# A change to a kernel

A Trainium2 kernel in Tile for eight cores. Each change is traced through the code before it is run; then its result is given, and at the end why.

## The inputs

From the reference program:

~~~python
kernel_name = 'mk_flamingo_gated_d1_seqx_r8_89dc6f'
~~~

The reference program's inputs, by name, type and shape, before any split over the cores:

~~~text
x: bfloat16 [8, 100, 256]
ctx_2048: bfloat16 [8, 1444, 256]
g_xattn: bfloat16 [1]
g_ffn: bfloat16 [1]
L0_xattn_Wq: bfloat16 [256, 2048]
L0_xattn_Wk: bfloat16 [256, 2048]
L0_xattn_Wv: bfloat16 [256, 2048]
L0_xattn_Wo: bfloat16 [2048, 256]
L0_ffn_gate_w: bfloat16 [64, 256]
L0_ffn_w_gate: bfloat16 [64, 176, 256]
L0_ffn_w_up: bfloat16 [64, 176, 256]
L0_ffn_w_down: bfloat16 [64, 256, 176]
L0_ffn_sh_gate: bfloat16 [352, 256]
L0_ffn_sh_up: bfloat16 [352, 256]
L0_ffn_sh_down: bfloat16 [256, 352]
~~~

## The kernel

This version passes the check below.

~~~python
import concourse.bass as bass
import concourse.tile as tile
from concourse import mybir
from concourse.masks import make_identity
F32 = mybir.dt.float32
BF16 = mybir.dt.bfloat16
ACT = mybir.ActivationFunctionType
ALU = mybir.AluOpType
AX = mybir.AxisListType
CORES = ("core_a", "core_b", "hbm")
S, D, NK, H, HD = 100, 256, 1444, 16, 128
E, F, EL, FS = 64, 176, 8, 352
CAP = 150
KT = 12
KLAST = NK - 11 * 128
GH = 4
GN = GH * S
FT = EL * F // 128
LO, HI = 1e-18, 1e18
SPLIT = ((0, 64), (64, 36))
def input_shard_spec():
    return {
        "x": (CORES, None, None),
        "ctx_2048": (CORES, None, None),
        "L0_ffn_w_gate": (CORES, None, None),
        "L0_ffn_w_up": (CORES, None, None),
        "L0_ffn_w_down": (CORES, None, None),
    }
def kernel(tc, ins, outs):
    nc = tc.nc
    out = outs[0]
    with (
        tc.sbuf_pool(name="big", bufs=1) as big,
        tc.sbuf_pool(name="work", bufs=2) as work,
        tc.psum_pool(name="ps_s", bufs=4) as ps_s,
        tc.psum_pool(name="ps_o", bufs=1) as ps_o,
        tc.psum_pool(name="ps_m", bufs=2) as ps_m,
    ):
        x_sb = big.tile([S, D], BF16, name="x_sb")
        ctx = big.tile([128, KT, D], BF16, name="ctx")
        ctx_d = ins["ctx_2048"][0]
        wq = [big.tile([128, 2, 512], BF16, name=f"wq{g}") for g in range(4)]
        wk = [big.tile([128, 2, 512], BF16, name=f"wk{g}") for g in range(4)]
        wv = big.tile([128, 2, H * HD], BF16, name="wv")
        wo = big.tile([128, H, D], BF16, name="wo")
        wq_d = ins["L0_xattn_Wq"][:, :].rearrange("(k p) n -> p k n", p=128)
        wk_d = ins["L0_xattn_Wk"][:, :].rearrange("(k p) n -> p k n", p=128)
        wv_d = ins["L0_xattn_Wv"][:, :].rearrange("(k p) n -> p k n", p=128)
        wo_d = ins["L0_xattn_Wo"][:, :].rearrange("(h p) n -> p h n", p=128)
        def cols(g):
            return slice(g * 512, (g + 1) * 512)
        def ctx_load(eng, a, b):
            eng.dma_start(ctx[:, a:b, :], ctx_d[a * 128 : b * 128, :].rearrange("(k p) d -> p k d", p=128))
        ones = big.tile([128, 512], BF16, name="ones")
        nc.vector.memset(ones[:], 1.0)
        nc.vector.memset(ctx[32:64, 11, :], 0.0)
        nc.vector.memset(ctx[64:128, 11, :], 0.0)
        nc.sync.dma_start(x_sb[:], ins["x"][0])
        nc.scalar.dma_start(wk[0][:], wk_d[:, :, cols(0)])
        nc.sync.dma_start(wq[0][:], wq_d[:, :, cols(0)])
        ctx_load(nc.scalar, 0, 4)
        ctx_load(nc.sync, 4, 8)
        ctx_load(nc.sync, 8, 11)
        nc.sync.dma_start(ctx[0:KLAST, 11, :], ctx_d[11 * 128 : NK, :])
        for g in range(1, 4):
            nc.sync.dma_start(wk[g][:], wk_d[:, :, cols(g)])
            nc.sync.dma_start(wq[g][:], wq_d[:, :, cols(g)])
            if g == 1:
                gsc = big.tile([128, 2], BF16, name="gsc")
                nc.sync.dma_start(gsc[:, 0:1], ins["g_xattn"][:].unsqueeze(0).to_broadcast([128, 1]))
                nc.sync.dma_start(gsc[:, 1:2], ins["g_ffn"][:].unsqueeze(0).to_broadcast([128, 1]))
                nc.sync.dma_start(wv[:, :, 0:1024], wv_d[:, :, 0:1024])
                nc.sync.dma_start(wo[:, 0:8, :], wo_d[:, 0:8, :])
        nc.sync.dma_start(wv[:, :, 1024:2048], wv_d[:, :, 1024:2048])
        nc.sync.dma_start(wo[:, 8:16, :], wo_d[:, 8:16, :])
        gw = big.tile([E, D], BF16, name="gw")
        nc.sync.dma_start(gw[:], ins["L0_ffn_gate_w"][:, :])
        wg = big.tile([128, FT, D], BF16, name="wg")
        wu = big.tile([128, FT, D], BF16, name="wu")
        wd = big.tile([128, 2, EL * F], BF16, name="wd")
        nc.sync.dma_start(
            wg[:], ins["L0_ffn_w_gate"][:, :, :].rearrange("e f d -> (e f) d").rearrange("(p t) d -> p t d", t=FT)
        )
        nc.sync.dma_start(
            wu[:], ins["L0_ffn_w_up"][:, :, :].rearrange("e f d -> (e f) d").rearrange("(p t) d -> p t d", t=FT)
        )
        for m in range(2):
            nc.sync.dma_start(
                wd[:, m, :].rearrange("p (e f) -> p e f", e=EL),
                ins["L0_ffn_w_down"][:, m * 128 : (m + 1) * 128, :].rearrange("e p f -> p e f"),
            )
        shg = big.tile([128, 3, D], BF16, name="shg")
        shu = big.tile([128, 3, D], BF16, name="shu")
        shd = big.tile([128, 2, FS], BF16, name="shd")
        for t, nm in ((shg, "L0_ffn_sh_gate"), (shu, "L0_ffn_sh_up")):
            nc.sync.dma_start(t[:, 0:2, :], ins[nm][0:256, :].rearrange("(k p) d -> p k d", p=128))
            nc.sync.dma_start(t[0:96, 2, :], ins[nm][256:352, :])
        nc.sync.dma_start(shd[:], ins["L0_ffn_sh_down"][:, :].rearrange("(k p) f -> p k f", p=128))
        mhalf = big.tile([S, 1], F32, name="mhalf")
        nc.gpsimd.memset(mhalf[:], -0.5)
        idf = big.tile([128, 128], F32, name="idf")
        make_identity(nc, idf[:])
        idb = big.tile([128, 128], BF16, name="idb")
        nc.vector.tensor_copy(idb[:], idf[:])
        onef = big.tile([128, 1], F32, name="onef")
        nc.vector.memset(onef[:], 1.0)
        pre = big.tile([1, 1], F32, name="pre")
        nc.scalar.activation(pre[:], onef[0:1, :], ACT.Exp)
        ctxT = big.tile([128, 2, KT * 128], BF16, name="ctxT")
        qkT = big.tile([128, 2, H * S], BF16, name="qkT")
        wgT = big.tile([128, 2, EL * F], BF16, name="wgT")
        wuT = big.tile([128, 2, EL * F], BF16, name="wuT")
        wdT = big.tile([128, FT, D], BF16, name="wdT")
        shgT = big.tile([128, 2, FS], BF16, name="shgT")
        shuT = big.tile([128, 2, FS], BF16, name="shuT")
        shdT = big.tile([128, 3, D], BF16, name="shdT")
        gwT = big.tile([128, 2, E], F32, name="gwT")
        xT_all = [big.tile([128, 8, 2 * n], BF16, name=f"xT_all{i}") for i, (_, n) in enumerate(SPLIT)]
        w_all = big.tile([EL, 8, 2 * S], BF16, name="w_all")
        y_all = [big.tile([128, 8, 2 * n], BF16, name=f"y_all{i}") for i, (_, n) in enumerate(SPLIT)]
        fin_all = big.tile([S, 8, D], BF16, name="fin_all")
        xT_own = [big.tile([128, 2 * n], BF16, name=f"xT_own{i}") for i, (_, n) in enumerate(SPLIT)]
        wT_own = big.tile([E, 2 * S], BF16, name="wT_own")
        y_own = [big.tile([128, 8, 2 * n], BF16, name=f"y_own{i}") for i, (_, n) in enumerate(SPLIT)]
        fin_own = big.tile([S, D], BF16, name="fin_own")
        x1 = big.tile([S, D], F32, name="x1")
        lall = big.tile([S, H], F32, name="lall")
        rall = big.tile([S, H], F32, name="rall")
        wba = [big.tile([128, 8 * n], BF16, name=f"wba{i}") for i, (_, n) in enumerate(SPLIT)]
        wkT = [big.tile([128, GH, D], BF16, name=f"wkT{i}") for i in range(2)]
        pbuf = [big.tile([128, KT, GN], BF16, name=f"pbuf{i}") for i in range(2)]
        def layernorm(src, dst, meanwhile=None):
            st = work.tile([S, 6], F32, name="bnst")
            mv = work.tile([S, 2], F32, name="bnmv")
            rs = work.tile([S, 1], F32, name="bnrs")
            nc.vector.bn_stats(st[:], src)
            nc.vector.bn_aggr(mv[:], st[:])
            nc.vector.tensor_scalar(rs[:], mv[:, 1:2], 1e-5, None, ALU.add)
            nc.gpsimd.tensor_tensor(rs[:], rs[:], mhalf[:], ALU.pow)
            if meanwhile:
                meanwhile()
            nc.vector.tensor_scalar(dst, src, mv[:, 0:1], rs[:], ALU.subtract, ALU.mult)
        def mtile(shape, dt, name):
            return ps_m.tile(shape, dt, name=name, tag="m")
        def stile(shape, dt, name):
            return ps_s.tile(shape, dt, name=name, tag="s")
        cc_cm = tc.collective(
            replica_groups=[list(range(8))],
            shared_outs=[xT_all[0][:], xT_all[1][:], w_all[:], y_all[0][:], y_all[1][:], fin_all[:]],
            sems=7,
        )
        cpv, cps = nc.vector.tensor_copy, nc.scalar.copy
        ORDER = {mybir.EngineType.PE, mybir.EngineType.Activation, mybir.EngineType.DVE}
        with cc_cm as cc:
            xn = big.tile([S, D], BF16, name="xn")
            layernorm(x_sb[:], xn[:])
            for p in pbuf:
                nc.gpsimd.memset(p[32:64, 11, :], 0.0)
                nc.gpsimd.memset(p[64:128, 11, :], 0.0)
            emat = big.tile([EL, 128], BF16, name="emat")
            nc.gpsimd.memset(emat[:], 1.0)
            nc.gpsimd.affine_select(
                out=emat[:], in_=emat[:], pattern=[[1, 128]], compare_op=ALU.is_ge, fill=0.0, base=0,
                channel_multiplier=-16,
            )
            nc.gpsimd.affine_select(
                out=emat[:], in_=emat[:], pattern=[[-1, 128]], compare_op=ALU.is_ge, fill=0.0, base=15,
                channel_multiplier=16,
            )
            one8 = big.tile([EL, 8], F32, name="one8")
            nc.vector.memset(one8[:], 1.0)
            tri = big.tile([S, S], BF16, name="tri")
            nc.gpsimd.memset(tri[:], 1.0)
            nc.gpsimd.affine_select(
                out=tri[:], in_=tri[:], pattern=[[1, S]], compare_op=ALU.is_ge, fill=0.0, base=0,
                channel_multiplier=-1,
            )
            tg = big.tile([128, 2], F32, name="tg")
            xnT = big.tile([128, 2, S], BF16, name="xnT")
            qT = [None] * 4
            def warm(n):
                for _ in range(n):
                    pt = stile([128, 512], F32, "pwarm")
                    nc.tensor.matmul(pt[:], ones[:, 0:128], ones[:], start=True, stop=True)
            def fill(n):
                pt = ps_o.tile([128, 512], F32, name="pfill", tag="ot0")
                for _ in range(n):
                    nc.tensor.matmul(pt[:], ones[:, 0:128], ones[:], start=True, stop=True)
            def xn_tr():
                pt = mtile([128, 2, 128], BF16, "ptx")
                for k in range(2):
                    nc.tensor.transpose(pt[:, k, 0:S], xn[:, k * 128 : (k + 1) * 128], idb[0:S, 0:S])
                cpv(xnT[:], pt[:, :, 0:S])
            def prep_w(g, cp=cpv):
                pw = mtile([128, 8, 128], BF16, "pw")
                for j in range(GH):
                    for k in range(2):
                        nc.tensor.transpose(pw[:, j * 2 + k, :], wk[g][:, k, j * HD : (j + 1) * HD], idb[:])
                cp(wkT[g % 2][:], pw[:].rearrange("p (j k) d -> p j (k d)", k=2))
            def prep_q(g):
                qT[g] = work.tile([128, GN], BF16, name="qT")
                step = 2 if g == 0 else GH
                for j0 in range(0, GH, step):
                    pq = mtile([128, GN], F32, "pq")
                    for j in range(j0, j0 + step):
                        for k in range(2):
                            nc.tensor.matmul(
                                pq[:, j * S : (j + 1) * S], wq[g][:, k, j * HD : (j + 1) * HD], xnT[:, k, :],
                                start=(k == 0), stop=(k == 1),
                            )
                    c = slice(j0 * S, (j0 + step) * S)
                    (cps if j0 else cpv)(qT[g][:, c], pq[:, c])
            def prep_k(g, k, cp=cpv):
                pk = mtile([128, GN], F32, "pk")
                for j in range(GH):
                    nc.tensor.matmul(
                        pk[:, j * S : (j + 1) * S], wkT[g % 2][:, j, k * 128 : (k + 1) * 128],
                        qT[g][:, j * S : (j + 1) * S], start=True, stop=True,
                    )
                cp(qkT[:, k, g * GN : (g + 1) * GN], pk[:])
            def ctx_tr(c, cp):
                pt = stile([128, 8, 128], BF16, "ptc")
                for j in range(4):
                    kt = c * 4 + j
                    for k in range(2):
                        nc.tensor.transpose(pt[:, k * 4 + j, :], ctx[:, kt, k * 128 : (k + 1) * 128], idb[:])
                cp(ctxT[:, :, c * 512 : (c + 1) * 512], pt[:].rearrange("p (k j) c -> p k (j c)", k=2))
            def score(g, kt):
                sc = stile([128, 512], F32, "sc")
                r = 128 if kt < 11 else KLAST
                for k in range(2):
                    nc.tensor.matmul(
                        sc[:, 0:GN], ctxT[:, k, kt * 128 : (kt + 1) * 128],
                        qkT[:, k, g * GN : (g + 1) * GN], start=(k == 0), stop=(k == 1),
                    )
                nc.scalar.activation(pbuf[g % 2][0:r, kt, :], sc[0:r, 0:GN], ACT.Exp, scale=HD**-0.5)
            ots = {}
            def pv(g, kt):
                if kt == 0:
                    ots[g] = [ps_o.tile([128, 512], F32, name=f"ot{m}") for m in range(2)]
                for m in range(2):
                    nc.tensor.matmul(
                        ots[g][m][:, 0:GN], ctx[:, kt, m * 128 : (m + 1) * 128], pbuf[g % 2][:, kt, :],
                        start=(kt == 0), stop=(kt == KT - 1),
                    )
            s6s, dgs, rls, oTs, uTs = {}, {}, {}, {}, {}
            def den_sum(g):
                p = pbuf[g % 2]
                s6 = work.tile([128, 6, GN], BF16, name="s6", bufs=1)
                nc.vector.tensor_add(s6[:], p[:, 0:6, :], p[:, 6:12, :])
                nc.vector.tensor_add(s6[:, 0:3, :], s6[:, 0:3, :], s6[:, 3:6, :])
                nc.vector.tensor_add(s6[:, 3, :], s6[:, 0, :], s6[:, 1, :])
                nc.vector.tensor_add(s6[:, 4, :], s6[:, 2, :], s6[:, 3, :])
                s6s[g] = s6
            def den_a(g):
                s6 = s6s[g]
                hs = slice(g * GH, (g + 1) * GH)
                pl = mtile([S, GH], F32, "pl")
                for j in range(GH):
                    nc.tensor.matmul(
                        pl[:, j : j + 1], s6[:, 4, j * S : (j + 1) * S], ones[:, 0:1], start=True, stop=True
                    )
                cpv(lall[:, hs], pl[:])
                nc.vector.reciprocal(rall[:, hs], lall[:, hs])
                dg = work.tile([S, GH, S], BF16, name="dg")
                nc.vector.tensor_mul(
                    dg[:], idb[0:S, 0:S].unsqueeze(1).to_broadcast([S, GH, S]),
                    rall[:, hs].unsqueeze(2).to_broadcast([S, GH, S]),
                )
                dgs[g] = dg
            def den_b(g):
                dg = dgs[g]
                pr = mtile([128, GN], F32, "pr")
                nc.tensor.matmul(
                    pr[:], ones[0:S, 0:128], dg[:].rearrange("p j q -> p (j q)"), start=True, stop=True
                )
                rls[g] = work.tile([128, GN], F32, name="rl")
                cps(rls[g][:], pr[:])
            def evict_o(g):
                oTs[g] = [work.tile([128, GN], BF16, name=f"oT{m}") for m in range(2)]
                step = 2 if g == 3 else GH
                for j0 in range(0, GH, step):
                    c = slice(j0 * S, (j0 + step) * S)
                    cpv(oTs[g][0][:, c], ots[g][0][:, c])
                    cps(oTs[g][1][:, c], ots[g][1][:, c])
            def u_mm(g):
                uTs[g] = work.tile([128, GN], BF16, name="uT")
                step = 2 if g == 3 else GH
                for j0 in range(0, GH, step):
                    pu = mtile([128, GN], F32, "pu")
                    for j in range(j0, j0 + step):
                        h = g * GH + j
                        for m in range(2):
                            nc.tensor.matmul(
                                pu[:, j * S : (j + 1) * S], wv[:, m, h * HD : (h + 1) * HD],
                                oTs[g][m][:, j * S : (j + 1) * S], start=(m == 0), stop=(m == 1),
                            )
                    c = slice(j0 * S, (j0 + step) * S)
                    nc.vector.tensor_mul(uTs[g][:, c], pu[:, c], rls[g][:, c])
            def px_mm(g):
                px = mtile([S, D], F32, "px")
                for j in range(GH):
                    nc.tensor.matmul(
                        px[:], uTs[g][:, j * S : (j + 1) * S], wo[:, g * GH + j, :],
                        start=(j == 0), stop=(j == GH - 1),
                    )
                nc.vector.scalar_tensor_tensor(
                    x1[:], px[:], tg[0:S, 0:1], x_sb[:] if g == 0 else x1[:], ALU.mult, ALU.add
                )
            def tr_gu(src, dst, t0, cp):
                n = min(4, FT - t0)
                pt = stile([128, 2, 4, 128], BF16, "ptw")
                for j in range(n):
                    for k in range(2):
                        nc.tensor.transpose(pt[:, k, j, :], src[:, t0 + j, k * 128 : (k + 1) * 128], idb[:])
                cp(
                    dst[:, :, t0 * 128 : (t0 + n) * 128],
                    pt[:].rearrange("p k j c -> p k (j c)")[:, :, 0 : n * 128],
                )
            def tr_d(t0, cp):
                n = min(4, FT - t0)
                pt = stile([128, 4, 2, 128], BF16, "ptd")
                for j in range(n):
                    for k in range(2):
                        nc.tensor.transpose(
                            pt[:, j, k, :], wd[:, k, :].rearrange("p (c t) -> p c t", t=FT)[:, :, t0 + j], idb[:]
                        )
                cp(wdT[:, t0 : t0 + n, :], pt[:, 0:n, :, :].rearrange("p j k d -> p j (k d)"))
            def tr_sh(src, dst, cp):
                pt = stile([128, 2, 512], BF16, "pts")
                for j in range(3):
                    r = 128 if j < 2 else 96
                    for k in range(2):
                        nc.tensor.transpose(
                            pt[:, k, j * 128 : j * 128 + r], src[0:r, j, k * 128 : (k + 1) * 128], idb[0:r, 0:r]
                        )
                cp(dst[:], pt[:, :, 0:FS])
            def tr_shd(cp):
                pt = stile([128, 3, 256], BF16, "pts2")
                for j in range(3):
                    r = 128 if j < 2 else 96
                    for k in range(2):
                        nc.tensor.transpose(
                            pt[0:r, j, k * 128 : (k + 1) * 128], shd[:, k, j * 128 : j * 128 + r], idb[:]
                        )
                cp(shdT[:, 0:2, :], pt[:, 0:2, :])
                cp(shdT[0:96, 2, :], pt[0:96, 2, :])
            def tr_gw(cp):
                pg = mtile([128, 2, E], BF16, "pg")
                for k in range(2):
                    nc.tensor.transpose(pg[:, k, :], gw[:, k * 128 : (k + 1) * 128], idb[0:E, 0:E])
                cp(gwT[:], pg[:])
            with tc.manual_schedule(engines=ORDER):
                warm(6)
                prep_w(0, cps)
                xn_tr()
                prep_q(0)
                ctx_tr(0, cps)
                prep_k(0, 0)
                prep_k(0, 1, cps)
                ctx_tr(1, cpv)
                for kt in range(4):
                    score(0, kt)
                prep_w(1)
                score(0, 4)
                score(0, 5)
                ctx_tr(2, cpv)
                score(0, 6)
                score(0, 7)
                prep_q(1)
                score(0, 8)
                score(0, 9)
                prep_k(1, 0)
                score(0, 10)
                score(0, 11)
                prep_k(1, 1)
                nc.scalar.activation(tg[:], gsc[:], ACT.Tanh)
                for g in range(4):
                    for i in range(6):
                        if g < 3:
                            score(g + 1, 2 * i)
                            score(g + 1, 2 * i + 1)
                        if i == 0 and g == 3:
                            tr_gw(cps)
                            tr_gu(wg, wgT, 0, cps)
                        if i == 0 and g > 0:
                            u_mm(g - 1)
                        pv(g, 2 * i)
                        pv(g, 2 * i + 1)
                        if i == 0:
                            if g < 2:
                                prep_w(g + 2)
                            den_sum(g)
                        if i == 1 and g > 0:
                            px_mm(g - 1)
                        if i == 2 and g < 2:
                            prep_q(g + 2)
                        if i == 3 and g < 2:
                            prep_k(g + 2, 0)
                        if i == 3:
                            den_a(g)
                        if i == 4:
                            if g < 2:
                                prep_k(g + 2, 1)
                            den_b(g)
                        if g == 3 and i == 5:
                            ok = work.tile([S, H], F32, name="ok")
                            cnt = work.tile([S, 1], F32, name="cnt")
                            nc.vector.tensor_scalar(ok[:], lall[:], LO, None, ALU.is_ge)
                            nc.vector.scalar_tensor_tensor(
                                ok[:], lall[:], HI, ok[:], ALU.is_le, ALU.mult, accum_out=cnt[:]
                            )
                            pc = mtile([1, 1], F32, "pc")
                            nc.tensor.matmul(pc[:], cnt[:], onef[0:S, :], start=True, stop=True)
                            flag = work.tile([1, 1], mybir.dt.int32, name="flag")
                            nc.vector.tensor_scalar(flag[:], pc[:], -1.0, float(S * H), ALU.mult, ALU.add)
                    evict_o(g)
                tr_gu(wg, wgT, 4, cps)
                u_mm(3)
                tr_gu(wg, wgT, 8, cpv)
                px_mm(3)
                tr_gu(wu, wuT, 0, cps)
                tr_gu(wu, wuT, 8, cps)
                tr_d(0, cps)
                fv = nc.values_load(flag[:], min_val=0, max_val=S * H)
                with tc.If(fv > 0):
                    cpv(x1[:], x_sb[:])
                    with tc.For_i(0, H, 1) as h:
                        srow = work.tile([S, 3, 482], F32, name="srow", bufs=1)
                        prow = work.tile([S, NK], BF16, name="prow", bufs=1)
                        mx = work.tile([S, 4], F32, name="mx")
                        for c in range(3):
                            w = 482 if c < 2 else NK - 964
                            sc = stile([128, 512], F32, "scx")
                            for k in range(2):
                                nc.tensor.matmul(
                                    sc[0:S, 0:w], qkT[:, k, bass.ds(h * S, S)],
                                    ctxT[:, k, c * 482 : c * 482 + w], start=(k == 0), stop=(k == 1),
                                )
                            cpv(srow[:, c, 0:w], sc[0:S, 0:w])
                        sflat = srow[:].rearrange("p c n -> p (c n)")[:, 0:NK]
                        nc.vector.reduce_max(mx[:, 0:1], sflat, axis=AX.X)
                        nc.vector.tensor_scalar(mx[:, 1:2], mx[:, 0:1], -(HD**-0.5), None, ALU.mult)
                        nc.scalar.activation(
                            prow[:], sflat, ACT.Exp, scale=HD**-0.5, bias=mx[:, 1:2], accum_out=mx[:, 2:3]
                        )
                        nc.vector.reciprocal(mx[:, 3:4], mx[:, 2:3])
                        px_ = pbuf[0]
                        for k0 in range(0, KT, 6):
                            pt = stile([128, 8, 128], BF16, "ptp")
                            for kt in range(k0, k0 + 6):
                                r = 128 if kt < 11 else KLAST
                                nc.tensor.transpose(
                                    pt[0:r, kt - k0, 0:S], prow[:, kt * 128 : kt * 128 + r], idb[0:S, 0:S]
                                )
                            n = 6 if k0 == 0 else 5
                            cpv(px_[:, k0 : k0 + n, 0:S], pt[:, 0:n, 0:S])
                            if n == 5:
                                cpv(px_[0:KLAST, 11, 0:S], pt[0:KLAST, 5, 0:S])
                        oT = work.tile([128, 2, S], BF16, name="oTx", bufs=1)
                        for m in range(2):
                            po = mtile([128, S], F32, "pox")
                            for kt in range(KT):
                                r = 128 if kt < 11 else KLAST
                                nc.tensor.matmul(
                                    po[:], ctx[0:r, kt, m * 128 : (m + 1) * 128], px_[0:r, kt, 0:S],
                                    start=(kt == 0), stop=(kt == KT - 1),
                                )
                            cpv(oT[:, m, :], po[:])
                        pu = mtile([128, S], F32, "pux")
                        for m in range(2):
                            nc.tensor.matmul(
                                pu[:], wv[:, m, bass.ds(h * HD, HD)], oT[:, m, :], start=(m == 0), stop=(m == 1)
                            )
                        uT = work.tile([128, S], BF16, name="uTx", bufs=1)
                        cpv(uT[:], pu[:])
                        px = mtile([S, D], F32, "pxz")
                        nc.tensor.matmul(px[:], uT[:], wo[:, bass.ds(h, 1), :], start=True, stop=True)
                        dx = work.tile([S, D], F32, name="dxx", bufs=1)
                        nc.vector.tensor_scalar(dx[:], px[:], mx[:, 3:4], tg[0:S, 0:1], ALU.mult, ALU.mult)
                        nc.vector.tensor_add(x1[:], x1[:], dx[:])
                xn2 = big.tile([S, D], F32, name="xn2")
                layernorm(x1[:], xn2[:], lambda: tr_gu(wu, wuT, 4, cpv))
                tr_sh(shg, shgT, cps)
                tr_sh(shu, shuT, cps)
                xnf = big.tile([128, 2, S], F32, name="xnf")
                pt = mtile([128, 2, 128], F32, "ptx2")
                for k in range(2):
                    nc.tensor.transpose(pt[:, k, 0:S], xn2[:, k * 128 : (k + 1) * 128], idf[0:S, 0:S])
                tr_d(4, cps)
                for hf, (t0, n) in enumerate(SPLIT):
                    cpv(xT_own[hf][:].rearrange("p (k t) -> p k t", k=2), pt[:, :, t0 : t0 + n])
                    cc.remote_dma_broadcast_einops(
                        xT_all[hf][:], xT_own[hf][:], remote_sem=cc.sems[0 if hf == 0 else 6], repeat="R p f -> S p R f"
                    )
                cpv(xnf[:], pt[:, :, 0:S])
                fill(1)
                plg = mtile([S, E], F32, "plg")
                for k in range(2):
                    nc.tensor.matmul(plg[:], xnf[:, k, :], gwT[:, k, :], start=(k == 0), stop=(k == 1))
                lg = big.tile([S, E], F32, name="lg")
                cpv(lg[:], plg[:])
                top = big.tile([S, 8], F32, name="top")
                nc.vector.max(top[:], lg[:])
                nmax = big.tile([S, 1], F32, name="nmax")
                nc.vector.tensor_scalar(nmax[:], top[:, 0:1], -1.0, None, ALU.mult)
                ex = big.tile([S, E], F32, name="ex")
                zs = big.tile([S, 1], F32, name="zs")
                nc.scalar.activation(ex[:], lg[:], ACT.Exp, bias=nmax[:], accum_out=zs[:])
                nc.scalar.activation(pre[:], onef[0:1, :], ACT.Silu)
                nc.vector.memset(top[:, 6:8], 3.0e38)
                rest = big.tile([S, E], F32, name="rest")
                nc.vector.match_replace(rest[:], top[:], lg[:], -3.0e38)
                msk = big.tile([S, E], BF16, name="msk")
                nc.vector.tensor_tensor(msk[:], rest[:], lg[:], ALU.not_equal)
                em = big.tile([S, E], F32, name="em")
                ts = big.tile([S, 1], F32, name="ts")
                nc.vector.scalar_tensor_tensor(em[:], ex[:], 1.0, msk[:], ALU.mult, ALU.mult, accum_out=ts[:])
                den = big.tile([S, 1], F32, name="den")
                nc.vector.scalar_tensor_tensor(den[:], zs[:], 1e-20, ts[:], ALU.mult, ALU.add)
                rden = big.tile([S, 1], F32, name="rden")
                nc.vector.reciprocal(rden[:], den[:])
                wgt = big.tile([S, E], F32, name="wgt")
                nc.vector.tensor_scalar(wgt[:], em[:], rden[:], 1e-30, ALU.mult, ALU.max)
                nc.vector.tensor_mul(wgt[:], wgt[:], msk[:])
                def route_send():
                    pwt = mtile([E, 256], F32, "pwt")
                    nc.tensor.transpose(pwt[:, 0:S], wgt[:], idf[0:S, 0:S])
                    nc.tensor.matmul(pwt[:, 128 : 128 + S], msk[:], tri[:], start=True, stop=True)
                    cpv(
                        wT_own[:].rearrange("e (i t) -> e i t", i=2),
                        pwt[:].rearrange("e (i t) -> e i t", i=2)[:, :, 0:S],
                    )
                    cc.remote_dma_broadcast_einops(
                        w_all[:], wT_own[:], remote_sem=cc.sems[1], rearrange="R (S e) t -> S e R t"
                    )
                hsh = big.tile([128, 3, S], BF16, name="hsh")
                psh = [ps_o.tile([128, 512], F32, name=f"psh{i}", tag=f"ot{i}") for i in range(2)]
                def pgu(j):
                    o = 0 if j < 2 else 2
                    return psh[j // 2][:, (j - o) * 2 * S : (j - o + 1) * 2 * S].rearrange("p (i t) -> p i t", i=2)
                def shared_mm(j):
                    r = 128 if j < 2 else 96
                    for i, wt in enumerate((shgT, shuT)):
                        for hf, (t0, n) in enumerate(SPLIT):
                            for k in range(2):
                                nc.tensor.matmul(
                                    pgu(j)[0:r, i, t0 : t0 + n], wt[:, k, j * 128 : j * 128 + r],
                                    xT_own[hf][:, k * n : (k + 1) * n], start=(k == 0), stop=(k == 1),
                                )
                def shared_ev(j):
                    r = 128 if j < 2 else 96
                    sg = work.tile([128, S], BF16, name="sgs")
                    nc.scalar.activation(sg[0:r, :], pgu(j)[0:r, 0, :], ACT.Silu)
                    nc.vector.tensor_mul(hsh[0:r, j, :], pgu(j)[0:r, 1, :], sg[0:r, :])
                z = big.tile([S, D], F32, name="z")
                def shared_down():
                    pz = mtile([S, D], F32, "pz")
                    for j in range(3):
                        r = 128 if j < 2 else 96
                        nc.tensor.matmul(pz[:], hsh[0:r, j, :], shdT[0:r, j, :], start=(j == 0), stop=(j == 2))
                    nc.vector.scalar_tensor_tensor(z[:], pz[:], tg[0:S, 1:2], x1[:], ALU.mult, ALU.add)
                cc.wait_inc(cc.sems[0], 16, acquire=[xT_all[0][:]])
                cc.wait_inc(cc.sems[6], 16, acquire=[xT_all[1][:]])
                cum = big.tile([EL, 8], F32, name="cum")
                thr = big.tile([EL, 8], F32, name="thr")
                wkeep = [big.tile([EL, 8, n], BF16, name=f"wkeep{i}") for i, (_, n) in enumerate(SPLIT)]
                xv = [t[:].rearrange("p r (k t) -> p r k t", k=2) for t in xT_all]
                def v(ap):
                    return ap.rearrange("p (r t) -> p r t", r=8)
                h0a = [big.tile([128, FT, 8 * n], BF16, name=f"h0a{i}") for i, (_, n) in enumerate(SPLIT)]
                gu = {}
                def gate_up(hf, ft):
                    gate_up_mm(hf, ft)
                    gate_up_ev(hf, ft)
                def gate_up_mm(hf, ft):
                    t0, n = SPLIT[hf]
                    N = 8 * n
                    fs = slice(ft * 128, (ft + 1) * 128)
                    pg_ = stile([128, 512], F32, "pg_")
                    pu_ = stile([128, 512], F32, "pu_")
                    for dst, wt in ((pg_, wgT), (pu_, wuT)):
                        for k in range(2):
                            nc.tensor.matmul(
                                v(dst[:, 0:N]), wt[:, k, fs], xv[hf][:, :, k, :],
                                start=(k == 0), stop=(k == 1),
                            )
                    gu[hf, ft] = (pg_, pu_)
                def gate_up_ev(hf, ft):
                    N = 8 * SPLIT[hf][1]
                    pg_, pu_ = gu.pop((hf, ft))
                    sg = work.tile([128, 512], BF16, name="sg", bufs=3)
                    nc.scalar.activation(sg[:, 0:N], pg_[:, 0:N], ACT.Silu)
                    nc.vector.tensor_mul(h0a[hf][:, ft, :], pu_[:, 0:N], sg[:, 0:N])
                def weights_count():
                    cc.wait_inc(cc.sems[1], 16, acquire=[w_all[:]])
                    cnt8 = w_all[:, :, 2 * S - 1]
                    nc.vector.tensor_tensor_scan(cum[:], one8[:], cnt8, 0.0, ALU.mult, ALU.add)
                    nc.vector.scalar_tensor_tensor(thr[:], cnt8, float(CAP), cum[:], ALU.add, ALU.subtract)
                def weights_keep(hf):
                    t0, n = SPLIT[hf]
                    nc.vector.tensor_tensor(
                        wkeep[hf][:], w_all[:, :, S + t0 : S + t0 + n],
                        thr[:].unsqueeze(2).to_broadcast([EL, 8, n]), ALU.is_le,
                    )
                    nc.vector.tensor_mul(wkeep[hf][:], wkeep[hf][:], w_all[:, :, t0 : t0 + n])
                def weights_spread(hf):
                    n = SPLIT[hf][1]
                    pb = mtile([128, 512], F32, "pb")
                    nc.tensor.matmul(
                        pb[:, 0 : 8 * n], emat[:], wkeep[hf][:].rearrange("e r t -> e (r t)"),
                        start=True, stop=True,
                    )
                    cps(wba[hf][:], pb[:, 0 : 8 * n])
                h1s, yps = {}, {}
                def weigh(hf, ft):
                    N = 8 * SPLIT[hf][1]
                    h1s[hf, ft] = work.tile([128, 512], BF16, name="h1", bufs=6)
                    nc.vector.tensor_mul(h1s[hf, ft][:, 0:N], h0a[hf][:, ft, :], wba[hf][:])
                def down(hf, ft):
                    N = 8 * SPLIT[hf][1]
                    if ft == 0:
                        yps[hf] = [ps_o.tile([128, 512], F32, name=f"yps{m}", tag=f"ot{m}") for m in range(2)]
                    for m in range(2):
                        nc.tensor.matmul(
                            yps[hf][m][:, 0:N], wdT[:, ft, m * 128 : (m + 1) * 128], h1s[hf, ft][:, 0:N],
                            start=(ft == 0), stop=(ft == FT - 1),
                        )
                def y_send(hf):
                    N = 8 * SPLIT[hf][1]
                    yo = y_own[hf][:].rearrange("p r (m t) -> p r m t", m=2)
                    cpv(yo[:, :, 0, :], v(yps[hf][0][:, 0:N]))
                    cps(yo[:, :, 1, :], v(yps[hf][1][:, 0:N]))
                    cc.remote_dma_broadcast_einops(
                        y_all[hf][:], y_own[hf][:], remote_sem=cc.sems[2 + hf], rearrange="R p S f -> S p R f"
                    )
                def acc_y(hf):
                    t0, n = SPLIT[hf]
                    acc = mtile([S, D], F32, "acc")
                    cc.wait_inc(cc.sems[2 + hf], 16, acquire=[y_all[hf][:]])
                    yv = y_all[hf][:].rearrange("p r (m t) -> p r m t", m=2)
                    for m in range(2):
                        for r in range(8):
                            nc.tensor.matmul(
                                acc[t0 : t0 + n, m * 128 : (m + 1) * 128], yv[:, r, m, :], idb[:],
                                start=(r == 0), stop=(r == 7),
                            )
                    nc.vector.scalar_tensor_tensor(
                        fin_own[t0 : t0 + n, :], acc[t0 : t0 + n, :], tg[t0 : t0 + n, 1:2], z[t0 : t0 + n, :],
                        ALU.mult, ALU.add,
                    )
                    cc.remote_dma_broadcast_einops(
                        fin_all[t0 : t0 + n, :, :], fin_own[t0 : t0 + n, :], remote_sem=cc.sems[4 + hf],
                        repeat="R p f -> S p R f",
                    )
                    cc.wait_inc(cc.sems[4 + hf], 16, acquire=[fin_all[t0 : t0 + n, :, :]])
                    nc.sync.dma_start(
                        out[:, t0 : t0 + n, :].rearrange("r p f -> p r f"), fin_all[t0 : t0 + n, :, :]
                    )
                fill(1)
                for j in range(3):
                    shared_mm(j)
                for ft in range(FT):
                    gate_up_mm(0, ft)
                    if ft == 1:
                        route_send()
                        gate_up_ev(0, 0)
                    if ft >= 1:
                        gate_up_ev(0, ft)
                    if ft == 2:
                        tr_shd(cps)
                    if ft == 3:
                        tr_d(8, cps)
                    if ft == 4:
                        weights_count()
                        weights_keep(0)
                        weights_keep(1)
                    if ft == 6:
                        weights_spread(0)
                        weights_spread(1)
                    if 7 <= ft <= 9:
                        shared_ev(ft - 7)
                    if ft >= 8:
                        weigh(0, ft - 8)
                weigh(0, 3)
                for ft in range(FT):
                    if ft + 4 < FT:
                        weigh(0, ft + 4)
                    down(0, ft)
                    if ft == 3:
                        shared_down()
                y_send(0)
                for ft in range(FT + 3):
                    if ft < FT:
                        gate_up(1, ft)
                        weigh(1, ft)
                    if ft >= 3:
                        down(1, ft - 3)
                    if ft == 6:
                        acc_y(0)
                y_send(1)
                acc_y(1)
~~~

## The check

Each version is built for the chip and then run in the instruction-level simulator with its race detector on. The run must end, and the outputs must be finite and agree with the reference within bounds. A version can fail by a data race, a semaphore race, a deadlock, NaN or inf, wrong values, a read of memory that it has not written, or a refusal by the build. The simulator fills memory that was never written with NaN and refuses most reads of bytes that still belong to an earlier tile. Tile gives a tile its slot at its first write; tiles of one tag take their slots in the order in which the code first writes them, while other ready work may be reordered; a deadlock over slots is found when the kernel is built.

## Change 1, to the kernel above

~~~diff
--- before.py
+++ after.py
@@ -191,11 +191,13 @@
                 for k in range(2):
                     nc.tensor.transpose(pt[:, k, 0:S], xn[:, k * 128 : (k + 1) * 128], idb[0:S, 0:S])
                 cpv(xnT[:], pt[:, :, 0:S])
-            def prep_w(g, cp=cpv):
+            def prep_w(g, cp=cpv, mid=None):
                 pw = mtile([128, 8, 128], BF16, "pw")
                 for j in range(GH):
                     for k in range(2):
                         nc.tensor.transpose(pw[:, j * 2 + k, :], wk[g][:, k, j * HD : (j + 1) * HD], idb[:])
+                    if mid and j == 1:
+                        mid()
                 cp(wkT[g % 2][:], pw[:].rearrange("p (j k) d -> p j (k d)", k=2))
             def prep_q(g):
                 qT[g] = work.tile([128, GN], BF16, name="qT")
@@ -209,7 +211,7 @@
                                 start=(k == 0), stop=(k == 1),
                             )
                     c = slice(j0 * S, (j0 + step) * S)
-                    (cps if j0 else cpv)(qT[g][:, c], pq[:, c])
+                    cpv(qT[g][:, c], pq[:, c])
             def prep_k(g, k, cp=cpv):
                 pk = mtile([128, GN], F32, "pk")
                 for j in range(GH):
@@ -313,10 +315,14 @@
                 for j in range(n):
                     for k in range(2):
                         nc.tensor.transpose(pt[:, k, j, :], src[:, t0 + j, k * 128 : (k + 1) * 128], idb[:])
-                cp(
-                    dst[:, :, t0 * 128 : (t0 + n) * 128],
-                    pt[:].rearrange("p k j c -> p k (j c)")[:, :, 0 : n * 128],
-                )
+                def ev(cp):
+                    cp(
+                        dst[:, :, t0 * 128 : (t0 + n) * 128],
+                        pt[:].rearrange("p k j c -> p k (j c)")[:, :, 0 : n * 128],
+                    )
+                if cp is None:
+                    return ev
+                ev(cp)
             def tr_d(t0, cp):
                 n = min(4, FT - t0)
                 pt = stile([128, 4, 2, 128], BF16, "ptd")
@@ -325,7 +331,11 @@
                         nc.tensor.transpose(
                             pt[:, j, k, :], wd[:, k, :].rearrange("p (c t) -> p c t", t=FT)[:, :, t0 + j], idb[:]
                         )
-                cp(wdT[:, t0 : t0 + n, :], pt[:, 0:n, :, :].rearrange("p j k d -> p j (k d)"))
+                def ev(cp):
+                    cp(wdT[:, t0 : t0 + n, :], pt[:, 0:n, :, :].rearrange("p j k d -> p j (k d)"))
+                if cp is None:
+                    return ev
+                ev(cp)
             def tr_sh(src, dst, cp):
                 pt = stile([128, 2, 512], BF16, "pts")
                 for j in range(3):
@@ -351,29 +361,28 @@
                     nc.tensor.transpose(pg[:, k, :], gw[:, k * 128 : (k + 1) * 128], idb[0:E, 0:E])
                 cp(gwT[:], pg[:])
             with tc.manual_schedule(engines=ORDER):
-                warm(6)
-                prep_w(0, cps)
-                xn_tr()
+                warm(5)
+                prep_w(0, cps, xn_tr)
                 prep_q(0)
-                ctx_tr(0, cps)
-                prep_k(0, 0)
-                prep_k(0, 1, cps)
-                ctx_tr(1, cpv)
+                ctx_tr(0, cpv)
+                prep_k(0, 0, cps)
+                prep_k(0, 1)
+                ctx_tr(1, cps)
                 for kt in range(4):
                     score(0, kt)
                 prep_w(1)
                 score(0, 4)
                 score(0, 5)
                 ctx_tr(2, cpv)
+                prep_q(1)
                 score(0, 6)
                 score(0, 7)
-                prep_q(1)
+                prep_k(1, 0)
                 score(0, 8)
                 score(0, 9)
-                prep_k(1, 0)
+                prep_k(1, 1)
                 score(0, 10)
                 score(0, 11)
-                prep_k(1, 1)
                 nc.scalar.activation(tg[:], gsc[:], ACT.Tanh)
                 for g in range(4):
                     for i in range(6):
@@ -420,6 +429,7 @@
                 tr_gu(wg, wgT, 8, cpv)
                 px_mm(3)
                 tr_gu(wu, wuT, 0, cps)
+                ev_wu4 = tr_gu(wu, wuT, 4, None)
                 tr_gu(wu, wuT, 8, cps)
                 tr_d(0, cps)
                 fv = nc.values_load(flag[:], min_val=0, max_val=S * H)
@@ -480,7 +490,7 @@
                         nc.vector.tensor_scalar(dx[:], px[:], mx[:, 3:4], tg[0:S, 0:1], ALU.mult, ALU.mult)
                         nc.vector.tensor_add(x1[:], x1[:], dx[:])
                 xn2 = big.tile([S, D], F32, name="xn2")
-                layernorm(x1[:], xn2[:], lambda: tr_gu(wu, wuT, 4, cpv))
+                layernorm(x1[:], xn2[:], lambda: ev_wu4(cpv))
                 tr_sh(shg, shgT, cps)
                 tr_sh(shu, shuT, cps)
                 xnf = big.tile([128, 2, S], F32, name="xnf")
@@ -494,7 +504,7 @@
                         xT_all[hf][:], xT_own[hf][:], remote_sem=cc.sems[0 if hf == 0 else 6], repeat="R p f -> S p R f"
                     )
                 cpv(xnf[:], pt[:, :, 0:S])
-                fill(1)
+                tr_shd(cpv)
                 plg = mtile([S, E], F32, "plg")
                 for k in range(2):
                     nc.tensor.matmul(plg[:], xnf[:, k, :], gwT[:, k, :], start=(k == 0), stop=(k == 1))
@@ -502,6 +512,7 @@
                 cpv(lg[:], plg[:])
                 top = big.tile([S, 8], F32, name="top")
                 nc.vector.max(top[:], lg[:])
+                ev_wd8 = tr_d(8, None)
                 nmax = big.tile([S, 1], F32, name="nmax")
                 nc.vector.tensor_scalar(nmax[:], top[:, 0:1], -1.0, None, ALU.mult)
                 ex = big.tile([S, E], F32, name="ex")
@@ -510,6 +521,7 @@
                 nc.scalar.activation(pre[:], onef[0:1, :], ACT.Silu)
                 nc.vector.memset(top[:, 6:8], 3.0e38)
                 rest = big.tile([S, E], F32, name="rest")
+                ev_wd8(cpv)
                 nc.vector.match_replace(rest[:], top[:], lg[:], -3.0e38)
                 msk = big.tile([S, E], BF16, name="msk")
                 nc.vector.tensor_tensor(msk[:], rest[:], lg[:], ALU.not_equal)
@@ -603,7 +615,7 @@
                         wkeep[hf][:], w_all[:, :, S + t0 : S + t0 + n],
                         thr[:].unsqueeze(2).to_broadcast([EL, 8, n]), ALU.is_le,
                     )
-                    nc.vector.tensor_mul(wkeep[hf][:], wkeep[hf][:], w_all[:, :, t0 : t0 + n])
+                    nc.vector.tensor_tensor(wkeep[hf][:], wkeep[hf][:], w_all[:, :, t0 : t0 + n], ALU.mult)
                 def weights_spread(hf):
                     n = SPLIT[hf][1]
                     pb = mtile([128, 512], F32, "pb")
@@ -657,9 +669,9 @@
                     nc.sync.dma_start(
                         out[:, t0 : t0 + n, :].rearrange("r p f -> p r f"), fin_all[t0 : t0 + n, :, :]
                     )
-                fill(1)
                 for j in range(3):
                     shared_mm(j)
+                fill(1)
                 for ft in range(FT):
                     gate_up_mm(0, ft)
                     if ft == 1:
@@ -667,19 +679,13 @@
                         gate_up_ev(0, 0)
                     if ft >= 1:
                         gate_up_ev(0, ft)
-                    if ft == 2:
-                        tr_shd(cps)
-                    if ft == 3:
-                        tr_d(8, cps)
+                    if 1 <= ft <= 3:
+                        shared_ev(ft - 1)
                     if ft == 4:
                         weights_count()
                         weights_keep(0)
-                        weights_keep(1)
                     if ft == 6:
                         weights_spread(0)
-                        weights_spread(1)
-                    if 7 <= ft <= 9:
-                        shared_ev(ft - 7)
                     if ft >= 8:
                         weigh(0, ft - 8)
                 weigh(0, 3)
@@ -687,8 +693,12 @@
                     if ft + 4 < FT:
                         weigh(0, ft + 4)
                     down(0, ft)
+                    if ft == 2:
+                        weights_keep(1)
                     if ft == 3:
                         shared_down()
+                    if ft == 6:
+                        weights_spread(1)
                 y_send(0)
                 for ft in range(FT + 3):
                     if ft < FT:
~~~

### Trace

1. Hunks, in order.
- `prep_w` gains `mid`, called after `j == 1`; tag "m" of `ps_m` (2 slots).
- `prep_q`: both halves are now copied out by `cpv`.
- `tr_gu` and `tr_d`: with `cp is None` they return the closure `ev`, so a tag "s" slot (4 slots) stays open longer.
- Opening: `warm(5)`, `xn_tr` inside `prep_w(0)`, copy engines swapped, `prep_q(1)` and `prep_k(1, *)` earlier.
- `ev_wu4` transposes before the `tc.If` and is evicted in the second `layernorm`.
- `tr_shd(cpv)` replaces `fill(1)` before `plg`.
- `ev_wd8`: `tr_d(8, None)` after the max, evicted before `match_replace`.
- `weights_keep`: `tensor_mul` becomes `tensor_tensor(..., ALU.mult)`.
- The second `fill(1)` moves from before the three `shared_mm` calls to after them; tag `ot0` of `ps_o` (`bufs=1`).
- `tr_shd` and `tr_d(8)` leave the gate loop; `shared_ev` moves from trips 7..9 to trips 1..3.
- `weights_keep(1)` and `weights_spread(1)` move into the down loop, at ft 2 and 6.

2. `prep_w(0, cps, xn_tr)`. `pw` is [128, 8, 128] bf16, 2048 bytes, one bank. After four transposes `xn_tr` opens `ptx`, the second "m" slot. Could two open tiles exhaust the tag? `ptx` is released by `cpv(xnT[:], ...)` and `pw` by `cps(wkT[0])`. The first `pq` takes whichever comes free, and neither copy depends on a `pq`. The transposes of `pw` and `ptx` lie in different banks, so their clearing of written-bits does not meet.

3. `prep_q(0)`: trips j0 = 0 and 2 write columns 0:200 and 200:400 of `qT[0]`, both on VectorE. `prep_k(0, k)` reads all 400 columns after both copies. `cps` is still defined and used elsewhere.

4. Earlier `prep_q(1)`: it needs `wq[1]` (loaded by DMA) and `xnT`. `prep_k(1, 0)` needs `wkT[1]`, written by `prep_w(1)`, which still stands ahead of it. `qT` has 2 slots, for g = 0 and 1. Columns 400:800 of `qkT` are written before `score(1, 0)`. All sources exist before their reads.

5. `ev_wu4`. The tile holds one of the four "s" slots across `tr_gu(wu, wuT, 8, cps)`, `tr_d(0, cps)` and the conditional block. Do `scx` and `ptp` still find slots? Each `scx` is released by `cpv(srow[:, c, 0:w], ...)` and each `ptp` by its copies into `px_`, so three free slots serve them one after another. The eviction captures its own `t0 = 4`, `n = 4` and writes columns 512:1024 of `wuT`, the same bytes as before. With FT = 11 the groups 0:4, 4:8 and 8:11 cover all of `wuT`.

6. `tr_shd(cpv)`: `shd` is loaded by DMA, `pts2` is 3*256*2 = 1536 bytes, and partitions 96:128 of chunk 2 are neither copied nor read (`shdT[0:r, j, :]`, r = 96). `ev_wd8` writes `wdT` tiles 8..10 from an "s" tile, with no later "s" tile needed before its copy. `down(0, 8)` reads them much later.

7. `weights_keep`: the new call has two bf16 SBUF inputs, both starting at partition 0; the operation is the same multiply. `weights_keep(1)` at down trip 2 precedes `weights_spread(1)` at trip 6, which writes `wba[1]` before `weigh(1, 0)`. `thr` and `w_all` stay live. `pz` at trip 3 and `pb` at trip 6 share "m" with room to spare.

8. The moved `fill(1)`. It executes `pt = ps_o.tile([128, 512], F32, name="pfill", tag="ot0")` and writes it by matmul. The tag has one slot. `psh[0]` carries `tag=f"ot{i}"` with i = 0, hence also `ot0`; `pgu(j)` picks `psh[j // 2]`, so j = 0 and 1 sit in `psh[0]` and j = 2 in `psh[1]`. Before the change `pfill` was first written ahead of `psh[0]`, had no reader, and gave the slot up at once. Now the first writes on `ot0` run: `psh[0]` (in `shared_mm(0)`), then `pfill`, then `yps[0]`. So `pfill` needs `psh[0]` released.

9. When is `psh[0]` released? Its last reads are in `shared_ev(1)`: the Silu on `pgu(1)[0:r, 0, :]` and the `tensor_mul` on `pgu(1)[0:r, 1, :]`. By `if 1 <= ft <= 3: shared_ev(ft - 1)`, this is trip ft = 2, and `shared_ev(0)` is trip ft = 1.

10. Can those reads run before `pfill`? The whole section stands under `tc.manual_schedule(engines=ORDER)`, with PE, Activation and DVE in the set; the evident meaning is that these three keep the written order. On ScalarE, `shared_ev(0)` stands behind the Silu of `gate_up_ev(0, 0)`, which reads `pg_` from `gate_up_mm(0, 0)`. On TensorE that matmul stands behind `pfill`'s matmul. The cycle is: `pfill` matmul → release of `psh[0]` → `shared_ev(1)` → `gate_up_ev(0, 0)` on ScalarE → `gate_up_mm(0, 0)` → `pfill` matmul. `gate_up_mm(0, 2)` is also ahead of `shared_ev(1)` in the text.

11. Could another path break it? The tag has `bufs=1`, so no second `ot0` slot exists; `psh[0]` cannot be dropped early because its values are needed in `hsh`. Only a scheduler free to lift `gate_up_mm` above `pfill` on TensorE would escape, and the ordered engine list speaks against that. The first use of `fill`, before `plg`, has been removed, so this is the only `pfill`.

12. Weighing: the other hunks keep their writers ahead of readers and their slots sufficient. The moved `fill(1)` closes a cycle over the single `ot0` slot on every schedule that keeps the written order. Slot deadlocks are found at build, so this should be met before any value is computed. The forecast is a deadlock, with the remaining doubt lying in how strictly the manual schedule holds TensorE's order.

Verdict before the run: it deadlocks (chance of passing: 5 in 100).

### Result

The version deadlocked.

~~~text
concourse.bass_interp.DeadlockException: Deadlock detected!
Tile scx_977 (needed by I-960, BassTileConditionalBlock from kernel.py::436) is waiting for a slot of tag 's' of pool 'ps_s' (bufs=4); only 1 of that tag's slots is held (by ptw_919), but this control-flow block can't start until as many are free as its body uses.
If the tiles on a line above must be live at the same time, raise bufs= for their tag or give some of them another tag.
Core 0, ins I-1053, InstBNStats from kernel.py::136 deadlocked waiting for instruction I-1048, InstTensorTensor from kernel.py::491 to complete in instruction I-1053
Core 0, ins I-1053, InstBNStats from kernel.py::136 deadlocked waiting for instruction I-961, InstTensorCopy from kernel.py::437 to complete in instruction I-1053
Core 0, ins I-1053, InstBNStats from kernel.py::136 deadlocked waiting for instruction I-960, BassTileConditionalBlock from kernel.py::436 to start in instruction I-1053
Core 0, ins I-1054, InstBNStatsAggregate from kernel.py::137 deadlocked waiting for instruction I-1053, InstBNStats from kernel.py::136 to complete in instruction I-1054
Core 0, ins I-1055, InstTensorScalarPtr from kernel.py::138 deadlocked waiting for instruction I-1054, InstBNStatsAggregate from kernel.py::137 to complete in instruction I-1055
Core 0, ins I-1056, InstTensorTensor from kernel.py::139 deadlocked waiting for instruction I-1055, InstTensorScalarPtr from kernel.py::138 to complete in instruction I-1056
Core 0, ins I-1057, InstTensorCopy from kernel.py::319 deadlocked waiting for instruction I-1055, InstTensorScalarPtr from kernel.py::138 to start in instruction I-1057
Core 0, ins I-1058, InstTensorScalarPtr from kernel.py::142 deadlocked waiting for instruction I-1048, InstTensorTensor from kernel.py::491 to complete in instruction I-1058
Core 0, ins I-1058, InstTensorScalarPtr from kernel.py::142 deadlocked waiting for instruction I-1054, InstBNStatsAggregate from kernel.py::137 to complete in instruction I-1058
[cut]
~~~

## Trying a fix

The message's first line says that block I-960, the `tc.If`, cannot start because `ptw_919` holds one of tag "s"'s four slots. The body writes three `scx` and two `ptp` tiles, so it likely claims all four. The new line `ev_wu4 = tr_gu(wu, wuT, 4, None)` leaves its `ptw` open, and `ev_wu4(cpv)` frees it only in the `layernorm` behind the block: a cycle. Step 5 let slots serve in turn, but the block claims them at entry. A repair must keep `ptw` off the body's tags "s" and "m". Tag `ot1` has one 2 KiB bank, free between `evict_o(3)` and `psh[1]`; using it keeps the transposes ahead of the block. The same slip, holding a slot past its next claimant, stands in the moved `fill(1)` (steps 8 to 10); `warm(1)` there takes an "s" slot instead.

~~~diff
--- before.py
+++ after.py
@@ -312,5 +312,8 @@
             def tr_gu(src, dst, t0, cp):
                 n = min(4, FT - t0)
-                pt = stile([128, 2, 4, 128], BF16, "ptw")
+                if cp is None:
+                    pt = ps_o.tile([128, 2, 4, 128], BF16, name="ptw", tag="ot1")
+                else:
+                    pt = stile([128, 2, 4, 128], BF16, "ptw")
                 for j in range(n):
                     for k in range(2):
@@ -672,5 +675,5 @@
                 for j in range(3):
                     shared_mm(j)
-                fill(1)
+                warm(1)
                 for ft in range(FT):
                     gate_up_mm(0, ft)
~~~

The block finds all four "s" slots free. The open `ptw` fills 2*4*128*2 = 2048 bytes, one bank, so PSUM stays at eight banks, and `psh[1]` follows its eviction. `pwarm` has no reader and needs one "s" slot after `ptd` is evicted, so `psh[0]` survives until `shared_ev(1)`. The remaining risk is a PSUM tile live across the block, or a further fault hidden behind the deadlock in the reordered opening. Chance of passing: 88 in 100.

The patched version passed the check.

The run confirms the two hunks together, not on a chip; neither was tested alone, so `warm(1)` proves no `pfill` deadlock. The patch cures the cycle and keeps the early transposes; `warm(1)` runs a matmul of the same shape as `fill(1)`, but into a tag "s" tile in place of `ot0`. "A repair must" is too strong: `tr_gu(wu, wuT, 4, None)` behind the block also serves. The "first line" is the second. `pwarm` need not wait for `ptd`: "s" has four slots.

## Why change 1 failed

The deciding rule comes from the message: a control-flow block cannot start until as many slots are free as its body uses. Three were free, so the need exceeds three, and with `bufs=4` it is four. In the first passing kernel `tr_gu(wu, wuT, 4, cpv)` transposed and copied after the block, so no tag "s" tile stayed open across it.

On a chip. The build stops while the instructions are being ordered, so no program exists and nothing reaches a chip.

The trace in hindsight. The forecast was right, but not by the cause that was reported: steps 8 to 11 decided it on `ot0`, while the message reports tag "s" at the conditional block.

Step 5 is false: "three free slots serve them one after another". Step 12 is false: "their slots sufficient"; `ev_wu4` leaves the block one short. In step 11, "Only a scheduler free to lift `gate_up_mm` above `pfill`" is false: `shared_ev(0)` and `shared_ev(1)` need only `shared_mm`, so lifting them above the `gate_up_ev` calls on ScalarE and VectorE, and on VectorE above the copy in `route_send` too, would also break the cycle.

The `pfill` cycle of steps 8 to 10 agrees with the code, but the printed message does not show it and no run tested it alone. The patched version lacks it, since `warm(1)` uses tag "s". Step 10 rested on a guess about `manual_schedule`.

To carry over. When a tile is first written before a control-flow block such as `tc.If` and last used after it, count the slots of its tag that stay free at the block's start against all the slots that tiles first written in the body use, not against one tile at a time.
